# A change to a kernel

A Trainium2 kernel in raw Bass. Each change is traced through the code before it is run; then its result is given, and at the end why.

## The inputs

From the reference program:

~~~python
kernel_name = 'mk_seq_postln_d1_jaxref_r8_97cdf3'
_drawn_inputs = setup_inputs
def setup_inputs(seed: int=0):
    np.random.seed(seed)
    _w = jnp.asarray
    def _L0_attn_setup():
        import jax, jax.numpy as jnp
        import numpy as np
        D = 128
        B, L = (4, 1024)
        EPS = 1e-06
        key = jax.random.key(seed)
        ks = jax.random.split(key, 5)
        scale = 0.02
        X = jax.random.normal(ks[0], (B, L, D), dtype=jnp.float32)
        Wq = jax.random.normal(ks[1], (D, D), dtype=jnp.float32) * scale
        Wk = jax.random.normal(ks[2], (D, D), dtype=jnp.float32) * scale
        Wv = jax.random.normal(ks[3], (D, D), dtype=jnp.float32) * scale
        Wc = jax.random.normal(ks[4], (D, D), dtype=jnp.float32) * scale
        return {'X': X, 'Wq': Wq, 'Wk': Wk, 'Wv': Wv, 'Wc': Wc}
    _L0_attn_in = _L0_attn_setup()
    def _L0_ffn_setup():
        import jax, jax.numpy as jnp
        import numpy as np
        B, S, D, F, E, TOP_K = (4, 256, 128, 512, 8, 2)
        LN_EPS = 1e-05
        key = jax.random.key(seed)
        ks = jax.random.split(key, 4)
        sc = lambda fan_in: 1.0 / np.sqrt(fan_in)
        return {'x': jax.random.normal(ks[0], (B, S, D), jnp.float32), 'W1': jax.random.normal(ks[1], (E, D, F), jnp.float32) * sc(D), 'b1': jnp.zeros((E, F), jnp.float32), 'W2': jax.random.normal(ks[2], (E, F, D), jnp.float32) * sc(F), 'b2': jnp.zeros((E, D), jnp.float32), 'Wr': jax.random.normal(ks[3], (D, E), jnp.float32) * sc(D), 'br': jnp.zeros((E,), jnp.float32), 'gamma': jnp.ones((D,), jnp.float32), 'beta': jnp.zeros((D,), jnp.float32)}
    _L0_ffn_in = _L0_ffn_setup()
    _d = {'L0_attn_X': _L0_attn_in['X'], 'L0_attn_Wq': _L0_attn_in['Wq'], 'L0_attn_Wk': _L0_attn_in['Wk'], 'L0_attn_Wv': _L0_attn_in['Wv'], 'L0_attn_Wc': _L0_attn_in['Wc'], 'L0_ffn_W1': _L0_ffn_in['W1'], 'L0_ffn_b1': _L0_ffn_in['b1'], 'L0_ffn_W2': _L0_ffn_in['W2'], 'L0_ffn_b2': _L0_ffn_in['b2'], 'L0_ffn_Wr': _L0_ffn_in['Wr'], 'L0_ffn_br': _L0_ffn_in['br'], 'L0_ffn_gamma': _L0_ffn_in['gamma'], 'L0_ffn_beta': _L0_ffn_in['beta']}
    _x0 = _d['L0_attn_X']
    _d['L0_attn_X'] = jax.random.normal(jax.random.fold_in(jax.random.key(seed), 1), (8, 256, 128), dtype=_x0.dtype)
    del _x0
    return _d
def setup_inputs(seed=0):
    import zlib
    import numpy as np
    out = dict(_drawn_inputs(seed))
    spreads = {'L0_ffn_b1': (0.0, 0.341),
     'L0_ffn_b2': (0.0, 0.278),
     'L0_ffn_br': (0.0, 0.1),
     'L0_ffn_gamma': (1.0, 0.2),
     'L0_ffn_beta': (0.0, 0.1)}
    factors = {'L0_attn_Wq': 8.0, 'L0_attn_Wk': 8.0, 'L0_attn_Wv': 8.0, 'L0_attn_Wc': 8.0}
    for name, (base, spread) in spreads.items():
        noise = np.random.default_rng([zlib.crc32(name.encode()), seed]).standard_normal(out[name].shape)
        drawn = base * np.exp(spread * noise) if base else spread * noise
        out[name] = jnp.asarray(drawn.astype(out[name].dtype))
    for name, factor in factors.items():
        out[name] = (out[name] * factor).astype(out[name].dtype)
    return out
~~~

## The kernel

This version passes the check below. Parts that the changes do not touch are left out, as marked.

~~~python
import concourse.bass as bass
from concourse import mybir
from contextlib import ExitStack
F32 = mybir.dt.float32
U32 = mybir.dt.uint32
ALU = mybir.AluOpType
ACT = mybir.ActivationFunctionType
AX = mybir.AxisListType
ATTN_EPS = 1e-6
LN_EPS = 1e-5
TOP_K = 2
def attention_free_moe_block(nc, xt_d, x_d, wkvqc_d, w1b_d, w2_d, b2_d, wr_d, rows_d, ident_d, out_d):
    B, S, D = x_d.shape
    E = w1b_d.shape[0]
    NF = w2_d.shape[2] // D
    F = NF * D
    NT = S // 128
    GB = 512 // S
    G, GS = B // GB, GB * S
    P = G + GB - 1
    WARM = 3
# ... lines 22 to 27 stand in the diff
        def psum(name, shape, dt=F32):
            return ctx.enter_context(nc.psum_tensor(name, shape, dt))
        def sem(name):
            return ctx.enter_context(nc.semaphore(name))
        xt = sb("xt", [D, B * S])
# ... lines 33 to 37 left out
        ident = sb("ident", [128, 128])
        ones = sb("ones", [128, S])
# ... lines 40 to 46 stand in the diff
        k_exp = sb("k_exp", [D, B * S])
        v_sb = sb("v_sb", [D, B * S])
        q_tanh = sb("q_tanh", [D, B * S])
        k_sum = [sb(f"k_sum{p}", [D, S]) for p in range(R)]
        k_inv = [sb(f"k_inv{p}", [D, S]) for p in range(R)]
        kv = [sb(f"kv{p}", [D, S]) for p in range(R)]
        kv_sum = [sb(f"kv_sum{p}", [D, S]) for p in range(R)]
        kv_gate = [sb(f"kv_gate{p}", [D, S]) for p in range(R)]
        o_t = [sb(f"o_t{p}", [D, S]) for p in range(R)]
        res1 = [sb(f"res1_{p}", [128, NT, D]) for p in range(R)]
# ... lines 57 to 81 left out
        y = [sb(f"y_{p}", [128, NT, D]) for p in range(2)]
        z = sb("z", [128, NT, D])
# ... lines 84 to 95 stand in the diff
        kvq_ps = [bank[0:3], bank[5:8]]
        first_kvq_ps = [[bank[3][:, 0:S], bank[4][:, 0:S], bank[2][:, 0:S]],
                        [bank[0][:, 0:S], bank[1][:, 0:S], bank[2][:, S:2 * S]]]
        warm_ps = bank[2][:, 0:S]
        attn_ps = bank[3][:, 0:S]
        x1t_ps = bank[4][:, 0:S]
        logit_ps = bank[4][:, S:S + E]
        h_ps = [bank[0:2], bank[5:7]]
        out_ps = [bank[2], bank[7]]
        last_out_ps = [out_ps[0][:, 0:D], h_ps[0][0][:, 0:D]]
        in_k = sem("in_k")
        in_vqc = sem("in_vqc")
        in_xt = [sem(f"in_xt{n}") for n in range(P)]
        in_x = [sem(f"in_x{n}") for n in range(2)]
        in_small = sem("in_small")
        const_ok = sem("const_ok")
# ... lines 112 to 117 left out
        q_tanh_ok = sem("q_tanh_ok")
# ... lines 119 to 122 left out
        kv_gate_ok = sem("kv_gate_ok")
        o_t_ok = sem("o_t_ok")
# ... lines 125 to 135 stand in the diff
        x1t_in_ps = sem("x1t_in_ps")
        x1_t_ok = sem("x1_t_ok")
# ... lines 138 to 150 left out
        w1_in = [sem(f"w1_in{s}") for s in range(R * TOP_K)]
        w2_in = [sem(f"w2_in{s}") for s in range(R * TOP_K)]
        b2_in = [sem(f"b2_in{s}") for s in range(R * TOP_K)]
        h_in_ps = sem("h_in_ps")
        h_ok = sem("h_ok")
        out_in_ps = sem("out_in_ps")
# ... lines 157 to 159 left out
        x1_b2_ok = sem("x1_b2_ok")
        x1_beta_ok = sem("x1_beta_ok")
        y0_ok = sem("y0_ok")
        y_ok = sem("y_ok")
        y_last_ok = sem("y_last_ok")
        z_ok = sem("z_ok")
        zg_ok = sem("zg_ok")
        u_ok = sem("u_ok")
        center_ok = sem("center_ok")
        fin_last_ok = sem("fin_last_ok")
        fin_ok = sem("fin_ok")
        out_dma = [sem(f"out_dma{p}") for p in range(2)]
# ... lines 172 to 177 stand in the diff
                sp.dma_start(xt[:, b * S:(b + 1) * S], xt_d[:, b * S:(b + 1) * S]).then_inc(in_xt[b], 16)
            for g in range(1, G):
                sp.dma_start(xt[:, g * GS:(g + 1) * GS], xt_d[:, g * GS:(g + 1) * GS]
                             ).then_inc(in_xt[pieces(GB * g) - 1], 16)
                if g == 1:
                    sp.dma_start(x_tok[:, 0:GB * NT, :], x_d[0:GB].rearrange("b (j t) d -> t (b j) d", t=128)).then_inc(in_x[0], 16)
# ... lines 184 to 186 left out
            sp.dma_start(x_tok[:, GB * NT:, :], x_d[GB:].rearrange("b (j t) d -> t (b j) d", t=128)).then_inc(in_x[1], 16)
            def fetch(b):
                sp.wait_ge(top_i_ok, b + 1)
                if b >= R:
                    sp.wait_ge(out_in_ps, TOP_K * (b - R + 1))
                    sp.wait_ge(x1_b2_ok, b - R + 1)
# ... lines 193 to 204 left out
            def store(b):
                if b < B - 1:
                    sp.wait_ge(fin_ok, b + 1)
                else:
                    sp.wait_ge(fin_last_ok, 1)
                sp.dma_start(out_d[b, :, :].rearrange("(j t) d -> t j d", t=128),
# ... lines 211 to 219 stand in the diff
        @block.tensor
        def _(pe):
            def project_first(b, n, ready):
                pe.wait_ge(in_xt[b], 16)
                pe.matmul(first_kvq_ps[b][n], wkvqc[:, n * D:(n + 1) * D], xt[:, b * S:(b + 1) * S], start=True,
                          stop=True).then_inc(ready, 1)
            def project(g, n, ready, read):
                if g >= 2:
                    pe.wait_ge(read, pieces(GB * (g - 2) + 1))
                pe.wait_ge(in_xt[pieces(GB * g) - 1], 16)
                pe.matmul(kvq_ps[g % 2][n][:, :], wkvqc[:, n * D:(n + 1) * D], xt[:, g * GS:(g + 1) * GS],
                          start=True, stop=True).then_inc(ready, 1)
# ... lines 232 to 240 left out
            def attn_out(b):
# ... lines 242 to 244 left out
                else:
                    pe.wait_ge(res1_ok, b)
                for t in range(NT):
                    mm = pe.matmul(attn_ps[:, t * D:(t + 1) * D], o_t[b % R][:, t * 128:(t + 1) * 128], wc_half[:, :],
                                   start=True, stop=True)
                mm.then_inc(attn_in_ps, 1)
            def transpose_x1(b):
# ... lines 252 to 256 left out
                for t in range(NT):
                    mm = pe.transpose(x1t_ps[:, t * 128:(t + 1) * 128], x1[b % R][:, t, :], ident[:, :])
                mm.then_inc(x1t_in_ps, 1)
            def router(b):
                pe.wait_ge(x1_t_ok, b + 1)
                pe.matmul(logit_ps, x1_sum[b % R][:, 0:1].to_broadcast([D, 128]), wr[:, :], start=True,
                          stop=True).then_inc(logit_in_ps, 1)
            def up(b, k, chunks=range(NF)):
                s = TOP_K * (b % R) + k
                if 0 in chunks:
                    pe.wait_ge(w1_in[s], 16 * (b // R + 1))
                    if b == 0:
                        pe.wait_ge(v_ok, pieces(GB * (G - 2 + k)))
                    else:
                        pe.wait_ge(h_ok, TOP_K * (b - 1) + k + 1)
                for c in chunks:
                    mm = pe.matmul(h_ps[k][c // 2][:, (c % 2) * S:(c % 2 + 1) * S], w1b[s][:, c * D:(c + 1) * D],
                                   x1_t[b % R][:, :], start=True, stop=True)
                    if c % 2:
                        mm.then_inc(h_in_ps, 1)
            def down(b, k):
                s = TOP_K * (b % R) + k
                pe.wait_ge(w2_in[s], 16 * (b // R + 1))
                pe.wait_ge(h_ok, TOP_K * b + k + 1)
                if k == 0 and b < 2:
                    pe.wait_ge(q_tanh_ok, pieces(GB * (G - 2 + b)))
                if k == 0 and b >= 2:
                    pe.wait_ge(y_ok, b - 1)
                for t in range(NT):
                    for c in range(NF):
                        mm = pe.matmul(out_ps[b % 2][:, k * S + t * D:k * S + (t + 1) * D],
                                       h_t[k][:, c, t * 128:(t + 1) * 128], w2[s][:, c, :],
                                       start=(c == 0), stop=(c == NF - 1))
                mm.then_inc(out_in_ps, 1)
            def down_last(b):
                k = TOP_K - 1
                s = TOP_K * (b % R) + k
                pe.wait_ge(w2_in[s], 16 * (b // R + 1))
                pe.wait_ge(h_ok, TOP_K * (b + 1))
                pe.wait_ge(y_ok, b)
                for t in range(NT):
                    for c in range(NF):
                        mm = pe.matmul(last_out_ps[t], h_t[k][:, c, t * 128:(t + 1) * 128], w2[s][:, c, :],
                                       start=(c == 0), stop=(c == NF - 1))
                    mm.then_inc(last_out_in_ps, 1)
            pe.wait_ge(const_ok, 1)
# ... lines 303 to 310 left out
            pe.wait_ge(q_tanh_ok, 1)
# ... lines 312 to 319 left out
            project_k(3)
            router(0)
# ... lines 322 to 348 stand in the diff
            act.dma_start(wkvqc[:, 0:D], wkvqc_d[:, 0:D]).then_inc(in_k, 16)
            act.dma_start(wkvqc[:, D:4 * D], wkvqc_d[:, D:4 * D]).then_inc(in_vqc, 16)
            def columns_and_source(p, n):
                if p < GB:
                    return slice(p * S, (p + 1) * S), first_kvq_ps[p][n]
                g = p - GB + 1
                return slice(g * GS, (g + 1) * GS), kvq_ps[g % 2][n][:, :]
            def exp_k(p):
                act.wait_ge(k_in_ps, p + 1)
                to, source = columns_and_source(p, 0)
                nc.scalar.activation(k_exp[:, to], source, ACT.Exp).then_inc(k_exp_ok, 1)
            def copy_v(p):
                act.wait_ge(v_in_ps, p + 1)
                to, source = columns_and_source(p, 1)
                nc.scalar.copy(v_sb[:, to], source).then_inc(v_ok, 1)
            def tanh_q(p):
                act.wait_ge(q_in_ps, p + 1)
# ... lines 366 to 379 stand in the diff
                nc.scalar.activation(x1_t[b % R][:, :], x1t_ps, ACT.Identity,
                                     accum_out=x1_sum[b % R][:, :]).then_inc(x1_t_ok, 1)
            def gelu(b, k):
                q = TOP_K * b + k
                if b >= 1:
                    act.wait_ge(out_in_ps, q - 1)
                for c in range(NF):
                    if c % 2 == 0:
                        act.wait_ge(h_in_ps, NF // 2 * q + c // 2 + 1)
# ... lines 389 to 391 left out
            def router_tanh8(b):
                act.wait_ge(neg_half_top_ok, b + 1)
                nc.scalar.activation(th8[b % R][:, :], top[b % R][:, :], ACT.Tanh, bias=neg_half_top[b % R][:, :],
                                     scale=0.5).then_inc(th8_ok, 1)
            def router_tanh2(b):
                act.wait_ge(gap_ok, b + 1)
# ... lines 398 to 407 stand in the diff
                if b >= 2:
                    act.wait_ge(out_dma[b % 2], 16 * (b // 2))
                norm(2, u[b % 2], fin[b % 2], b, fin_ok)
# ... lines 411 to 419 left out
            act.wait_ge(const_ok, 3)
            nc.scalar.activation(gelu_warm[:, :], ones[:, 0:1], ACT.Gelu)
            tanh_q(P - 2)
            copy_v(P - 1)
            norm1(1)
# ... lines 425 to 461 stand in the diff
                return a[:, b * S:(b + 1) * S]
            def sum_keys(b):
                dve.wait_ge(k_exp_ok, pieces(b))
                nc.vector.tensor_tensor_scan(k_sum[b % R][:, :], ones[:, :], cols(k_exp, b), ATTN_EPS, ALU.mult,
                                             ALU.add).then_inc(k_sum_ok, 1)
            def invert_keys(b):
                dve.wait_ge(k_sum_ok, b + 1)
                nc.vector.reciprocal(k_inv[b % R][:, :], k_sum[b % R][:, :]).then_inc(k_inv_ok, 1)
            def sum_kv(b):
                dve.wait_ge(kv_ok, b + 1)
                nc.vector.tensor_tensor_scan(kv_sum[b % R][:, :], ones[:, :], kv[b % R][:, :], 0.0, ALU.mult,
                                             ALU.add).then_inc(kv_sum_ok, 1)
            def gate_kv(b):
                dve.wait_ge(q_tanh_ok, pieces(b))
                dve.wait_ge(kv_sum_ok, b + 1)
                nc.vector.scalar_tensor_tensor(out=kv_gate[b % R][:, :], in0=cols(q_tanh, b), scalar=1.0,
                                               in1=kv_sum[b % R][:, :], op0=ALU.add,
                                               op1=ALU.mult).then_inc(kv_gate_ok, 1)
            def attend(b):
                dve.wait_ge(kv_gate_ok, b + 1)
                dve.wait_ge(k_inv_ok, b + 1)
                nc.vector.tensor_tensor(o_t[b % R][:, :], kv_gate[b % R][:, :], k_inv[b % R][:, :],
                                        ALU.mult).then_inc(o_t_ok, 1)
            def add_x(b):
                dve.wait_ge(attn_in_ps, b + 1)
# ... lines 487 to 504 stand in the diff
                                               op0=ALU.mult, op1=ALU.add).then_inc(logits_ok, 1)
            def sort_logits(b):
                dve.wait_ge(logits_ok, b + 1)
                nc.vector.max(top[b % R][:, :], logits[b % R][:, :]).then_inc(top_ok, 1)
            def find_experts(b):
                dve.wait_ge(top_ok, b + 1)
                nc.vector.max_index(top_i[b % R][:, :], top[b % R][:, :], logits[b % R][:, :]).then_inc(top_i_ok, 1)
            def below_top(b):
                nc.vector.tensor_scalar(neg_half_top[b % R][:, :], top[b % R][:, 0:1], -0.5, None,
                                        ALU.mult).then_inc(neg_half_top_ok, 1)
            def exp_denominator(b):
                dve.wait_ge(th8_ok, b + 1)
                nc.vector.tensor_scalar(den8[b % R][:, :], th8[b % R][:, :], -1.0, 1.0, ALU.mult,
                                        ALU.add).then_inc(den8_ok, 1)
            def exp_inverse(b):
                dve.wait_ge(den8_ok, b + 1)
                nc.vector.reciprocal(inv8[b % R][:, :], den8[b % R][:, :]).then_inc(inv8_ok, 1)
            def exp_gap(b):
                dve.wait_ge(inv8_ok, b + 1)
                nc.vector.tensor_tensor(gap[b % R][:, :], inv8[b % R][:, 0:2], inv8[b % R][:, 1::-1],
                                        ALU.subtract).then_inc(gap_ok, 1)
            def exp_sum(b):
                dve.wait_ge(inv8_ok, b + 1)
                nc.vector.tensor_scalar(exp8[b % R][:, :], inv8[b % R][:, :], 2.0, -float(E), ALU.mult, ALU.add,
                                        accum_out=sum8[b % R][:, :]).then_inc(sum8_ok, 1)
            def exp_sum_inverse(b):
                dve.wait_ge(sum8_ok, b + 1)
                nc.vector.reciprocal(isum8[b % R][:, :], sum8[b % R][:, :]).then_inc(isum8_ok, 1)
            def top_weights(b):
                dve.wait_ge(th2_ok, b + 1)
                nc.vector.tensor_scalar(w_top[b % R][:, :], th2[b % R][:, :], 0.5, 0.5, ALU.mult,
# ... lines 536 to 547 stand in the diff
            def combine_last(b, t):
                dve.wait_ge(y0_ok, b + 1)
# ... lines 550 to 558 stand in the diff
                dve.wait_ge(zg_ok, b + 1)
                nc.vector.tensor_tensor(u[b % 2][:, :, :], zg[:, :, :], x1_beta[b % R][:, :, :],
                                        ALU.add).then_inc(u_ok, 1)
# ... lines 562 to 588 stand in the diff
                                                       scalar=scale[:, t:t + 1],
                                                       in1=x1_beta[b % R][:, t, :], op0=ALU.mult, op1=ALU.add)
# ... lines 591 to 605 stand in the diff
            sum_keys(0)
            invert_keys(0)
            sum_kv(0)
            gate_kv(0)
            attend(0)
            sum_keys(1)
# ... lines 612 to 621 stand in the diff
            dve.wait_ge(in_small, 48)
            add_br(0)
            sum_kv(2)
# ... lines 625 to 731 stand in the diff
            def k_times_v(b):
                pool.wait_ge(k_exp_ok, pieces(b))
                pool.wait_ge(v_ok, pieces(b))
                if b >= R:
# ... lines 736 to 748 stand in the diff
                    s = TOP_K * (b % R) + k
                    pool.wait_ge(b2_in[s], 16 * (b // R + 1))
                    m = nc.gpsimd.tensor_scalar(b2w[k][:, :], b2[s][:, :], w_top[b % R][:, k:k + 1], 1.0, ALU.mult,
                                                ALU.mult)
                m.then_inc(b2w_ok, 1)
                pool.wait_ge(b2w_ok, b + 1)
                nc.gpsimd.tensor_tensor(b2c[:, :], b2w[0][:, :], b2w[1][:, :], ALU.add).then_inc(b2c_ok, 1)
            def add_b2(b):
                pool.wait_ge(b2c_ok, b + 1)
                pool.wait_ge(x1_ok, b + 1)
                nc.gpsimd.tensor_tensor(x1_b2[b % R][:, :, :], x1[b % R][:, :, :],
                                        b2c[:, :].unsqueeze(1).to_broadcast([128, NT, D]), ALU.add
                                        ).then_inc(x1_b2_ok, 1)
            def add_beta(b):
                pool.wait_ge(x1_ok, b + 1)
                nc.gpsimd.tensor_tensor(x1_beta[b % R][:, :, :], x1[b % R][:, :, :],
                                        beta_row.unsqueeze(1).to_broadcast([128, NT, D]), ALU.add
                                        ).then_inc(x1_beta_ok, 1)
            def scale_gamma(b):
                pool.wait_ge(z_ok, b + 1)
                nc.gpsimd.tensor_tensor(zg[:, :, :], z[:, :, :], gamma_row.unsqueeze(1).to_broadcast([128, NT, D]),
                                        ALU.mult).then_inc(zg_ok, 1)
# ... lines 771 to 806 stand in the diff
    from concourse.bass_utils import run_bass_kernel_spmd as _run
    X = _np.asarray(inputs["L0_attn_X"])
    W1, W2 = _np.asarray(inputs["L0_ffn_W1"]), _np.asarray(inputs["L0_ffn_W2"])
    B, S, D = X.shape
    E, _, F = W1.shape
    NF = F // D
# ... lines 813 to 831 left out
~~~

## The check

Each version is built for the chip and then run in the instruction-level simulator with its race detector on. The run must end, and the outputs must be finite and agree with the reference within bounds. A version can fail by a data race, a semaphore race, a deadlock, NaN or inf, wrong values, a read of memory that it has not written, or a refusal by the build. The simulator fills memory that was never written with NaN and refuses most reads of bytes that still belong to an earlier tile.

## Change 1, to the kernel above

~~~diff
--- before.py
+++ after.py
@@ -22,6 +22,7 @@
     R = 4
     assert D == 128 and S == 256 and B % 2 == 0 and B >= 6
     DVE_NORM2 = B - 2
+    GROUP_LAG = (0, 4, 5)
     with ExitStack() as ctx:
         def sb(name, shape, dt=F32):
             return ctx.enter_context(nc.sbuf_tensor(name, shape, dt))
@@ -40,7 +41,7 @@
         gelu_warm = sb("gelu_warm", [128, 1])
         sqrt_warm = sb("sqrt_warm", [128, 1])
         eps_col = sb("eps_col", [128, 1])
-        neg_half = sb("neg_half", [128, NT])
+        neg_half = sb("neg_half", [128, 3, NT])
         br_row = rows[:, 0:E]
         gamma_row = rows[:, E:E + D]
         beta_row = rows[:, E + D:E + 2 * D]
@@ -84,12 +85,13 @@
         zg = sb("zg", [128, NT, D])
         u = [sb(f"u_{p}", [128, NT, D]) for p in range(2)]
         fin = [sb(f"fin{p}", [128, NT, D]) for p in range(2)]
-        stats = [[sb(f"stats{n}_{p}", [128, NT, 6]) for p in range(R)] for n in range(3)]
-        mv = [[sb(f"mv{n}_{p}", [128, NT, 2]) for p in range(R)] for n in range(3)]
-        var_eps = [[sb(f"var_eps{n}_{p}", [128, NT]) for p in range(R)] for n in range(3)]
-        neg_mean = [[sb(f"neg_mean{n}_{p}", [128, NT]) for p in range(R)] for n in range(3)]
-        rstd = [[sb(f"rstd{n}_{p}", [128, NT]) for p in range(R)] for n in range(3)]
-        shift = [[sb(f"shift{n}_{p}", [128, NT]) for p in range(R)] for n in range(3)]
+        stats = [sb(f"stats{p}", [128, 3, NT, 3]) for p in range(R)]
+        var_eps = [sb(f"var_eps{p}", [128, 3, NT]) for p in range(R)]
+        neg_mean = [sb(f"neg_mean{p}", [128, 3, NT]) for p in range(R)]
+        rstd = [sb(f"rstd{p}", [128, 3, NT]) for p in range(R)]
+        shift = [sb(f"shift{p}", [128, 3, NT]) for p in range(R)]
+        last_stats = [sb(f"last_stats{n}", [128, NT, 3]) for n in range(3)]
+        last_neg_mean = [sb(f"last_neg_mean{n}", [128, NT]) for n in range(3)]
         std = [sb(f"std{n}", [128, NT]) for n in range(3)]
         last_rstd = [sb(f"last_rstd{n}", [128, NT]) for n in range(3)]
         bank = [psum(f"bank{n}", [128, 512]) for n in range(8)]
@@ -125,11 +127,11 @@
         attn_in_ps = sem("attn_in_ps")
         res1_ok = sem("res1_ok")
         stats_ok = [sem(f"stats_ok{n}") for n in range(3)]
-        mv_ok = [sem(f"mv_ok{n}") for n in range(3)]
-        neg_mean_ok = [sem(f"neg_mean_ok{n}") for n in range(3)]
-        eps_ok = [sem(f"eps_ok{n}") for n in range(3)]
-        rstd_ok = [sem(f"rstd_ok{n}") for n in range(3)]
-        shift_ok = [sem(f"shift_ok{n}") for n in range(3)]
+        eps_ok = sem("eps_ok")
+        neg_mean_ok = sem("neg_mean_ok")
+        rstd_ok = sem("rstd_ok")
+        shift_ok = sem("shift_ok")
+        last_neg_mean_ok = [sem(f"last_neg_mean_ok{n}") for n in range(3)]
         std_ok = [sem(f"std_ok{n}") for n in range(3)]
         last_rstd_ok = [sem(f"last_rstd_ok{n}") for n in range(3)]
         x1_ok = sem("x1_ok")
@@ -172,6 +174,9 @@
         block = ctx.enter_context(nc.Block())
         def pieces(b):
             return b + 1 if b < GB else b // GB + GB
+        def members(g):
+            own = [(n, g - GROUP_LAG[n]) for n in range(3)]
+            return [(n, b) for n, b in own if 0 <= b < (B if n == 0 else B - 1)]
         @block.sync
         def _(sp):
             for b in range(GB):
@@ -211,9 +216,9 @@
                              fin[b % 2][:, :, :]).then_inc(out_dma[b % 2], 16)
             for b in range(B):
                 fetch(b)
-                if b >= 3:
-                    store(b - 3)
-            for b in range(B - 3, B):
+                if b >= 5:
+                    store(b - 5)
+            for b in range(B - 5, B):
                 store(b)
             for p in range(2):
                 sp.wait_ge(out_dma[p], 16 * (B // 2))
@@ -322,27 +327,24 @@
             attn_out(1)
             project_q(2)
             project_v(3)
-            attn_out(2)
             project_q(3)
             transpose_x1(1)
-            up(0, 0, range(0, NF // 2))
             router(1)
-            up(0, 0, range(NF // 2, NF))
-            for b in range(B):
-                if 0 < b and b + 2 < B:
-                    transpose_x1(b + 2)
-                up(b, 1)
-                if b == 0:
-                    transpose_x1(b + 2)
+            for b in range(-1, B):
+                if b >= 0:
+                    up(b, 1)
                 if b + 3 < B:
                     attn_out(b + 3)
-                down(b, 0)
-                if b + 2 < B:
-                    router(b + 2)
+                if b >= 0:
+                    down(b, 0)
                 if b + 1 < B:
                     up(b + 1, 0)
-                if b < B - 1:
+                if b + 3 < B:
+                    transpose_x1(b + 3)
+                if 0 <= b < B - 1:
                     down(b, 1)
+                if b + 3 < B:
+                    router(b + 3)
             down_last(B - 1)
         @block.scalar
         def _(act):
@@ -366,14 +368,16 @@
                 to, source = columns_and_source(p, 2)
                 nc.scalar.activation(q_tanh[:, to], source, ACT.Tanh, scale=0.5).then_inc(q_tanh_ok, 1)
             def norm(n, src, dst, b, done):
-                act.wait_ge(shift_ok[n], b + 1)
+                g = b + GROUP_LAG[n]
+                act.wait_ge(shift_ok, g + 1)
                 for t in range(NT):
-                    a = nc.scalar.activation(dst[:, t, :], src[:, t, :], ACT.Identity, bias=shift[n][b % R][:, t:t + 1],
-                                             scale=rstd[n][b % R][:, t:t + 1])
+                    a = nc.scalar.activation(dst[:, t, :], src[:, t, :], ACT.Identity,
+                                             bias=shift[g % R][:, n, t:t + 1], scale=rstd[g % R][:, n, t:t + 1])
                 a.then_inc(done, 1)
             def norm1(b):
                 if b >= R:
                     act.wait_ge(x1_beta_ok, b - R + 1)
+                    act.wait_ge(x1_b2_ok, b - R + 1)
                 norm(0, res1[b % R], x1[b % R], b, x1_ok)
             def evacuate_x1t(b):
                 act.wait_ge(x1t_in_ps, b + 1)
@@ -398,10 +402,10 @@
                 act.wait_ge(isum8_ok, b + 1)
                 nc.scalar.activation(th2[b % R][:, :], gap[b % R][:, :], ACT.Tanh,
                                      scale=isum8[b % R][:, :]).then_inc(th2_ok, 1)
-            def root(n, b):
-                act.wait_ge(mv_ok[n], NT * (b + 1))
-                nc.scalar.activation(std[n][:, :], mv[n][b % R][:, :, 1], ACT.Sqrt, bias=eps_col[:, :]
-                                     ).then_inc(std_ok[n], 1)
+            def root(n):
+                act.wait_ge(stats_ok[n], B)
+                nc.scalar.activation(std[n][:, :], last_stats[n][:, :, 2], ACT.Sqrt, bias=eps_col[:, :],
+                                     scale=1.0 / D).then_inc(std_ok[n], 1)
             def norm2(b):
                 norm(1, y[b % 2], z, b, z_ok)
             def norm3(b):
@@ -425,37 +429,27 @@
             tanh_q(P - 1)
             evacuate_x1t(1)
             router_tanh8(0)
-            gelu(0, 0)
-            norm1(2)
-            router_tanh8(1)
-            for b in range(B + 1):
-                if 0 < b and b + 2 < B:
-                    evacuate_x1t(b + 2)
-                if b == B - 1:
-                    router_tanh2(b)
-                if b < B:
+            for b in range(-1, B + 1):
+                if 0 <= b < B:
                     gelu(b, 1)
-                if 1 < b < B - 1:
-                    norm3(b - 2)
-                if b == 0:
-                    evacuate_x1t(b + 2)
-                if b < B - 1:
-                    router_tanh2(b)
-                if 0 < b and b - 1 < DVE_NORM2:
-                    norm2(b - 1)
-                if b > 1 and b == B - 1:
-                    norm3(b - 2)
-                    nc.scalar.activation(sqrt_warm[:, :], ones[:, 0:1], ACT.Sqrt)
-                if b == B:
-                    root(1, b - 1)
-                    norm3(b - 2)
-                    root(2, b - 1)
+                if b + 2 < B:
+                    router_tanh8(b + 2)
+                if b + 1 < B:
+                    router_tanh2(b + 1)
                 if b + 3 < B:
                     norm1(b + 3)
                 if b + 1 < B:
                     gelu(b + 1, 0)
-                if b + 2 < B:
-                    router_tanh8(b + 2)
+                if b + 3 < B:
+                    evacuate_x1t(b + 3)
+                if 1 <= b and b - 1 < DVE_NORM2:
+                    norm2(b - 1)
+                if b >= 2:
+                    norm3(b - 2)
+                if b == B - 1:
+                    nc.scalar.activation(sqrt_warm[:, :], ones[:, 0:1], ACT.Sqrt)
+            root(1)
+            root(2)
         @block.vector
         def _(dve):
             def cols(a, b):
@@ -487,18 +481,21 @@
                 dve.wait_ge(in_x[0 if b < GB else 1], 16)
                 nc.vector.tensor_tensor(res1[b % R][:, :, :], attn_ps.rearrange("p (j d) -> p j d", d=D),
                                         x_tok[:, b * NT:(b + 1) * NT, :], ALU.add).then_inc(res1_ok, 1)
-            def tile_stats(n, src, b, ready):
-                dve.wait_ge(ready, b + 1)
-                for t in range(NT):
-                    nc.vector.bn_stats(stats[n][b % R][:, t, :], src[:, t, :]).then_inc(stats_ok[n], 1)
-            def aggregate(n, b):
-                for t in range(NT):
-                    dve.wait_ge(stats_ok[n], NT * b + t + 1)
-                    nc.vector.bn_aggr(mv[n][b % R][:, t, :], stats[n][b % R][:, t, :]).then_inc(mv_ok[n], 1)
-            def prepare_norm(n, b):
-                dve.wait_ge(mv_ok[n], NT * (b + 1))
-                nc.vector.tensor_scalar(var_eps[n][b % R][:, :], mv[n][b % R][:, :, 1], LN_EPS, None, ALU.add).then_inc(eps_ok[n], 1)
-                negate_mean(n, b)
+            def pair_stats(n, src, b, ready, count):
+                dve.wait_ge(ready, count)
+                g = b + GROUP_LAG[n]
+                to = last_stats[n][:, :, :] if n > 0 and b == B - 1 else stats[g % R][:, n, :, :]
+                nc.vector.bn_stats(to.rearrange("p t s -> p (t s)"),
+                                   src[:, :, :].rearrange("p t d -> p d t")).then_inc(stats_ok[n], 1)
+            def prepare_norms(g):
+                own = members(g)
+                first, end = own[0][0], own[-1][0] + 1
+                for n, b in own:
+                    dve.wait_ge(stats_ok[n], b + 1)
+                nc.vector.tensor_scalar(var_eps[g % R][:, first:end, :], stats[g % R][:, first:end, :, 2], 1.0 / D, LN_EPS,
+                                        ALU.mult, ALU.add).then_inc(eps_ok, 1)
+                nc.vector.tensor_scalar(neg_mean[g % R][:, first:end, :], stats[g % R][:, first:end, :, 1], -1.0, None,
+                                        ALU.mult).then_inc(neg_mean_ok, 1)
             def add_br(b):
                 dve.wait_ge(logit_in_ps, b + 1)
                 nc.vector.scalar_tensor_tensor(out=logits[b % R][:, :], in0=logit_ps, scalar=1.0 / S, in1=br_row,
@@ -536,12 +533,13 @@
                                         ALU.add).then_inc(w_top_ok, 1)
             def combine_first(b):
                 dve.wait_ge(x1_b2_ok, b + 1)
-                dve.wait_ge(out_in_ps, TOP_K * (b + 1) if b < B - 1 else TOP_K * b + 1)
+                dve.wait_ge(out_in_ps, TOP_K * b + 1)
                 nc.vector.scalar_tensor_tensor(out=y0[:, :, :], in0=expert_out(b, 0), scalar=w_top[b % R][:, 0:1],
                                                in1=x1_b2[b % R][:, :, :], op0=ALU.mult,
                                                op1=ALU.add).then_inc(y0_ok, 1)
             def combine_second(b):
                 dve.wait_ge(y0_ok, b + 1)
+                dve.wait_ge(out_in_ps, TOP_K * (b + 1))
                 nc.vector.scalar_tensor_tensor(out=y[b % 2][:, :, :], in0=expert_out(b, 1),
                                                scalar=w_top[b % R][:, 1:2], in1=y0[:, :, :], op0=ALU.mult,
                                                op1=ALU.add).then_inc(y_ok, 1)
@@ -550,9 +548,6 @@
                 dve.wait_ge(last_out_in_ps, t + 1)
                 nc.vector.scalar_tensor_tensor(out=y[b % 2][:, t, :], in0=last_out_ps[t], scalar=w_top[b % R][:, 1:2],
                                                in1=y0[:, t, :], op0=ALU.mult, op1=ALU.add).then_inc(y_last_ok, 1)
-            def stats_last(b, t):
-                dve.wait_ge(y_last_ok, t + 1)
-                nc.vector.bn_stats(stats[1][b % R][:, t, :], y[b % 2][:, t, :]).then_inc(stats_ok[1], 1)
             def expert_out(b, k):
                 return out_ps[b % 2][:, k * S:(k + 1) * S].rearrange("p (j d) -> p j d", d=D)
             def add_x1(b):
@@ -562,27 +557,34 @@
             def invert_root(n):
                 dve.wait_ge(std_ok[n], 1)
                 nc.vector.reciprocal(last_rstd[n][:, :], std[n][:, :]).then_inc(last_rstd_ok[n], 1)
-            def negate_mean(n, b):
-                nc.vector.tensor_scalar(neg_mean[n][b % R][:, :], mv[n][b % R][:, :, 0], -1.0, None,
-                                        ALU.mult).then_inc(neg_mean_ok[n], 1)
-            def center_last(b):
-                dve.wait_ge(neg_mean_ok[1], b + 1)
+            def negate_last_mean(n):
+                dve.wait_ge(stats_ok[n], B)
+                nc.vector.tensor_scalar(last_neg_mean[n][:, :], last_stats[n][:, :, 1], -1.0, None,
+                                        ALU.mult).then_inc(last_neg_mean_ok[n], 1)
+            def center(b):
+                g = b + GROUP_LAG[1]
+                if b < B - 1:
+                    dve.wait_ge(neg_mean_ok, g + 1)
+                    minus = neg_mean[g % R][:, 1, :]
+                else:
+                    dve.wait_ge(last_neg_mean_ok[1], 1)
+                    minus = last_neg_mean[1][:, :]
                 for t in range(NT):
                     if b == B - 1 and t == 1:
                         invert_root(1)
-                    c = nc.vector.scalar_tensor_tensor(out=z[:, t, :], in0=y[b % 2][:, t, :],
-                                                       scalar=neg_mean[1][b % R][:, t:t + 1], in1=gamma_row,
-                                                       op0=ALU.add, op1=ALU.mult)
+                    c = nc.vector.scalar_tensor_tensor(out=z[:, t, :], in0=y[b % 2][:, t, :], scalar=minus[:, t:t + 1],
+                                                       in1=gamma_row, op0=ALU.add, op1=ALU.mult)
                 c.then_inc(center_ok, 1)
-            def scale_last(b):
+            def scale_center(b):
                 dve.wait_ge(center_ok, b - DVE_NORM2 + 1)
                 dve.wait_ge(x1_beta_ok, b + 1)
+                g = b + GROUP_LAG[1]
                 if b < B - 1:
-                    dve.wait_ge(rstd_ok[1], b + 1)
-                    scale = rstd[1][b % R]
+                    dve.wait_ge(rstd_ok, g + 1)
+                    scale = rstd[g % R][:, 1, :]
                 else:
                     dve.wait_ge(last_rstd_ok[1], 1)
-                    scale = last_rstd[1]
+                    scale = last_rstd[1][:, :]
                 dve.wait_ge(fin_ok, b - 1)
                 for t in range(NT):
                     c = nc.vector.scalar_tensor_tensor(out=u[b % 2][:, t, :], in0=z[:, t, :],
@@ -591,15 +593,15 @@
                 c.then_inc(u_ok, 1)
             def finish_last(b):
                 dve.wait_ge(last_rstd_ok[2], 1)
-                dve.wait_ge(neg_mean_ok[2], b + 1)
+                dve.wait_ge(last_neg_mean_ok[2], 1)
                 dve.wait_ge(out_dma[b % 2], 16 * (b // 2))
                 for t in range(NT):
-                    c = nc.vector.tensor_scalar(fin[b % 2][:, t, :], u[b % 2][:, t, :], neg_mean[2][b % R][:, t:t + 1],
+                    c = nc.vector.tensor_scalar(fin[b % 2][:, t, :], u[b % 2][:, t, :], last_neg_mean[2][:, t:t + 1],
                                                 last_rstd[2][:, t:t + 1], ALU.add, ALU.mult)
                 c.then_inc(fin_last_ok, 1)
             nc.vector.memset(ones[:, :], 1.0).then_inc(const_ok, 1)
             nc.vector.memset(eps_col[:, :], LN_EPS).then_inc(const_ok, 1)
-            nc.vector.memset(neg_half[:, :], -0.5).then_inc(const_ok, 1)
+            nc.vector.memset(neg_half[:, :, :], -0.5).then_inc(const_ok, 1)
             dve.wait_ge(in_vqc, 16)
             nc.vector.tensor_scalar(wc_half[:, :], wkvqc[:, 3 * D:4 * D], 0.5, None, ALU.mult).then_inc(wc_ok, 1)
             dve.wait_ge(const_ok, 3)
@@ -612,10 +614,9 @@
             sum_kv(1)
             sum_keys(2)
             add_x(0)
-            tile_stats(0, res1[0], 0, res1_ok)
-            aggregate(0, 0)
-            prepare_norm(0, 0)
+            pair_stats(0, res1[0], 0, res1_ok, 1)
             gate_kv(1)
+            prepare_norms(0)
             invert_keys(1)
             attend(1)
             invert_keys(2)
@@ -625,107 +626,70 @@
             sort_logits(0)
             add_x(1)
             find_experts(0)
-            tile_stats(0, res1[1], 1, res1_ok)
+            pair_stats(0, res1[1], 1, res1_ok, 2)
             gate_kv(2)
-            aggregate(0, 1)
             below_top(0)
-            prepare_norm(0, 1)
+            prepare_norms(1)
             attend(2)
-            sum_kv(3)
-            sum_keys(3)
-            add_x(2)
-            tile_stats(0, res1[2], 2, res1_ok)
-            aggregate(0, 2)
-            gate_kv(3)
-            prepare_norm(0, 2)
-            sum_keys(4)
             exp_denominator(0)
-            add_br(1)
             exp_inverse(0)
-            sort_logits(1)
             exp_gap(0)
-            find_experts(1)
-            below_top(1)
             exp_sum(0)
-            invert_keys(3)
-            attend(3)
-            for b in range(B + 1):
-                last, now, soon, attn, far = b - 1, b, b + 2, b + 3, b + 4
-                if now == B - 1:
-                    exp_sum_inverse(now)
-                if b > 0:
-                    combine_first(last)
-                if now < B - 1:
-                    exp_sum_inverse(now)
-                if now == B - 1:
-                    top_weights(now)
-                if 0 < b < B:
+            exp_sum_inverse(0)
+            for b in range(-1, B):
+                last, older, soon, attn, far = b - 1, b - 2, b + 2, b + 3, b + 4
+                if last >= 0:
                     combine_second(last)
-                if 0 < b < B:
-                    tile_stats(1, y[last % 2], last, y_ok)
-                    aggregate(1, last)
-                if 0 < b and far < B:
-                    sum_keys(far)
-                if now == B:
-                    combine_last(last, 0)
-                    stats_last(last, 0)
-                    tile_stats(2, u[(last - 1) % 2], last - 1, u_ok)
-                    combine_last(last, 1)
-                    aggregate(2, last - 1)
-                    stats_last(last, 1)
-                    aggregate(1, last)
-                    prepare_norm(2, last - 1)
-                if 0 < b < B:
-                    prepare_norm(1, last)
-                if now == B:
-                    dve.wait_ge(mv_ok[1], NT * B)
-                    negate_mean(1, last)
+                    pair_stats(1, y[last % 2], last, y_ok, last + 1)
+                if soon < B:
+                    add_br(soon)
+                    sort_logits(soon)
+                    find_experts(soon)
+                    below_top(soon)
+                if older >= 0:
+                    add_x1(older)
+                    pair_stats(2, u[older % 2], older, u_ok, older + 1)
                 if attn < B:
                     add_x(attn)
-                if attn < B:
-                    tile_stats(0, res1[attn % R], attn, res1_ok)
-                    aggregate(0, attn)
-                if now < B - 1:
-                    top_weights(now)
-                if attn < B:
-                    prepare_norm(0, attn)
+                    pair_stats(0, res1[attn % R], attn, res1_ok, attn + 1)
+                prepare_norms(b + 3)
+                if b + 1 < B:
+                    top_weights(b + 1)
+                if far < B:
+                    sum_keys(far)
+                if soon < B:
+                    exp_denominator(soon)
                 if far < B:
                     invert_keys(far)
                 if soon < B:
-                    add_br(soon)
+                    exp_inverse(soon)
                 if far < B:
                     sum_kv(far)
                 if soon < B:
-                    sort_logits(soon)
-                if b + 1 < B:
-                    exp_denominator(b + 1)
-                if soon < B:
-                    find_experts(soon)
-                    below_top(soon)
-                if 0 < b and last < DVE_NORM2:
-                    add_x1(last)
-                if last >= DVE_NORM2:
-                    center_last(last)
-                    scale_last(last)
-                if b + 1 < B:
-                    exp_inverse(b + 1)
+                    exp_gap(soon)
+                    exp_sum(soon)
                 if far < B:
                     gate_kv(far)
-                if 0 < b != B - 1:
-                    tile_stats(2, u[last % 2], last, u_ok)
-                    aggregate(2, last)
-                if b + 1 < B:
-                    exp_gap(b + 1)
+                if last == DVE_NORM2:
+                    center(last)
+                    scale_center(last)
+                if b >= 0:
+                    combine_first(b)
+                if soon < B:
+                    exp_sum_inverse(soon)
                 if far < B:
                     attend(far)
-                if 0 < b < B - 1:
-                    prepare_norm(2, last)
-                if now == B:
-                    dve.wait_ge(mv_ok[2], NT * B)
-                    negate_mean(2, last)
-                    invert_root(2)
-                if b + 1 < B:
-                    exp_sum(b + 1)
+            pair_stats(2, u[(B - 2) % 2], B - 2, u_ok, B - 1)
+            prepare_norms(B - 2 + GROUP_LAG[2])
+            for t in range(NT):
+                combine_last(B - 1, t)
+            pair_stats(1, y[(B - 1) % 2], B - 1, y_last_ok, NT)
+            negate_last_mean(1)
+            center(B - 1)
+            scale_center(B - 1)
+            pair_stats(2, u[(B - 1) % 2], B - 1, u_ok, B)
+            negate_last_mean(2)
+            invert_root(2)
             finish_last(B - 1)
         @block.gpsimd
         def _(pool):
@@ -736,13 +700,16 @@
                     pool.wait_ge(kv_sum_ok, b - R + 1)
                 nc.gpsimd.tensor_tensor(kv[b % R][:, :], k_exp[:, b * S:(b + 1) * S], v_sb[:, b * S:(b + 1) * S],
                                         ALU.mult).then_inc(kv_ok, 1)
-            def rsqrt(n, b):
-                pool.wait_ge(eps_ok[n], b + 1)
-                nc.gpsimd.tensor_tensor(rstd[n][b % R][:, :], var_eps[n][b % R][:, :], neg_half[:, :], ALU.pow).then_inc(rstd_ok[n], 1)
-                pool.wait_ge(neg_mean_ok[n], b + 1)
-                pool.wait_ge(rstd_ok[n], b + 1)
-                nc.gpsimd.tensor_tensor(shift[n][b % R][:, :], neg_mean[n][b % R][:, :], rstd[n][b % R][:, :],
-                                        ALU.mult).then_inc(shift_ok[n], 1)
+            def rsqrt(g):
+                own = members(g)
+                first, end = own[0][0], own[-1][0] + 1
+                pool.wait_ge(eps_ok, g + 1)
+                nc.gpsimd.tensor_tensor(rstd[g % R][:, first:end, :], var_eps[g % R][:, first:end, :],
+                                        neg_half[:, first:end, :], ALU.pow).then_inc(rstd_ok, 1)
+                pool.wait_ge(neg_mean_ok, g + 1)
+                pool.wait_ge(rstd_ok, g + 1)
+                nc.gpsimd.tensor_tensor(shift[g % R][:, first:end, :], neg_mean[g % R][:, first:end, :],
+                                        rstd[g % R][:, first:end, :], ALU.mult).then_inc(shift_ok, 1)
             def weigh_b2(b):
                 pool.wait_ge(w_top_ok, b + 1)
                 for k in range(TOP_K):
@@ -771,36 +738,21 @@
             k_times_v(0)
             k_times_v(1)
             pool.wait_ge(const_ok, 3)
-            rsqrt(0, 0)
+            rsqrt(0)
             k_times_v(2)
-            k_times_v(3)
-            rsqrt(0, 1)
+            rsqrt(1)
             pool.wait_ge(in_small, 48)
-            rsqrt(0, 2)
-            for b in range(B + 1):
+            for b in range(-1, B + 1):
+                if b >= 2 and b - 2 < DVE_NORM2:
+                    scale_gamma(b - 2)
+                if b + 1 < B:
+                    add_beta(b + 1)
                 if b + 4 < B:
                     k_times_v(b + 4)
-                if b == B - 1:
-                    weigh_b2(b)
-                if 0 < b < B:
-                    rsqrt(1, b - 1)
-                if b == B - 1:
-                    add_b2(b)
-                if b < B - 1:
-                    add_beta(b)
-                if 0 < b and b - 1 < DVE_NORM2:
-                    scale_gamma(b - 1)
-                if b + 3 < B:
-                    rsqrt(0, b + 3)
-                if b < B - 1:
-                    weigh_b2(b)
-                    add_b2(b)
-                if b == B - 1:
-                    add_beta(b)
-                if b == B:
-                    rsqrt(2, b - 2)
-                if 0 < b < B - 1:
-                    rsqrt(2, b - 1)
+                rsqrt(b + 3)
+                if b + 1 < B:
+                    weigh_b2(b + 1)
+                    add_b2(b + 1)
 def kernel(**inputs):
     import numpy as _np
     import concourse.bacc as _bacc
~~~

### Trace

**Step 1. The diff in order.**
- Constants and buffers: `GROUP_LAG = (0, 4, 5)` is added. `neg_half` becomes [128,3,NT]. `stats`, `var_eps`, `neg_mean`, `rstd`, `shift` become R slots of [128,3,NT(,3)]. `last_stats` and `last_neg_mean` are new; `mv` is gone.
- Semaphores: `mv_ok` goes. `eps_ok`, `neg_mean_ok`, `rstd_ok`, `shift_ok` become single, counted by group g. `last_neg_mean_ok` is new. `members(g)` is new.
- SP: `store` lags `fetch` by 5 instead of 3.
- PE: the loop runs from b = -1, with `attn_out`, `transpose_x1`, `router` all at b+3.
- ACT: `norm` reads group slots, `root` reads `last_stats`, and the loop is reordered.
- DVE: `pair_stats` (one `bn_stats` for both tiles), `prepare_norms`, `combine_first` waits `TOP_K * b + 1`, `combine_second` gains `TOP_K * (b + 1)`, `center`, `scale_center`, and a new loop order.
- Pool: `rsqrt(g)` for a group, with a new loop order.

**Step 2. Sizes and groups.** B=8, S=256, D=128, NT=2, GB=2, G=4, P=5, R=4, DVE_NORM2=6. `members(0..3)` holds n=0 only. `members(4)` = (0,4),(1,0); `members(5)` = (0,5),(1,1),(2,0); `members(8)` = (1,4),(2,3); `members(10)` = (1,6),(2,5); `members(11)` = (2,6). All are contiguous in n, so `first:end` covers written entries only. DVE calls `prepare_norms` for 0, 1, then 2..10 in the loop, then 11. Pool calls `rsqrt` for 0, 1, then 2..11. The counts agree.

**Step 3. Are the stats written before they are read, and with what meaning?** In trip b the calls use g = (b-1)+4, (b-2)+5 and b+3, all b+3, and `prepare_norms(b + 3)` follows with `dve.wait_ge(stats_ok[n], b + 1)`. The source `p t d -> p d t` interleaves the two tiles, so even elements are t=0 and odd are t=1. Six outputs as two triples, with column 1 a mean and column 2 a sum of squares scaled by 1/D, are consistent with a split into even and odd elements; the Trainium skill does not say what the layout is. Nothing printed contradicts it.

**Step 4. Single buffers z and zg.** `norm2(b)` writes z after `shift_ok` b+5. Pool runs `scale_gamma(b-1)` at the top of trip b+1, before `rsqrt(b+4)`, so the z read is over. `add_x1(b-1)` in DVE trip b+1 precedes `prepare_norms(b+4)`, which leads to `z_ok` and then `scale_gamma(b)`; zg is safe. `center(6)` comes after `add_x1(5)` has seen `zg_ok` 6.

**Step 5. x1_beta, y, u, fin.** `add_beta(4)` is in Pool trip 3, after `rsqrt(5)` of trip 2. That waited `eps_ok` 6, issued after `add_x1(0)` in DVE trip 2. `combine_second(b)` rewrites `y[b % 2]` in trip b+1, after `add_x1(b-2)` in trip b, which implies `norm2(b-2)` ended. For u, `norm3(b-2)` is issued on ACT before `norm2(b)`, and `scale_center` waits `fin_ok` b-1: 5, then 6. `norm3` waits `out_dma`, and `finish_last(7)` waits 48 on parity 1, which stores 1, 3, 5 give.

**Step 6. Can the queues lock?** `norm3(2)` in ACT trip 4 needs `store(0)`, behind `fetch(5)`, which needs `find_experts(5)` (DVE trip 3) and `out_in_ps` 4 (PE trip 1). `norm3(4)` in trip 6 needs `store(2)` behind `fetch(7)`: DVE trip 5 and `out_in_ps` 8, PE trip 3. PE `transpose_x1(b+3)` needs `norm1(b+3)`, issued on ACT before `gelu(b+1,0)`, whose `out_in_ps` 2b+1 comes from `down(b,0)`, already issued. At the tail `root(1)` waits `stats_ok[1]` 8, given by the last `pair_stats(1, ...)`; before it `norm3(6)` needs `shift_ok` 12, from group 11. No cycle appears.

**Step 7. Bank 4.** `add_br` reads `logit_ps` while `transpose_x1` writes the same bank. Is `add_br(b+3)` over before `transpose_x1(b+4)`? The transpose's input is `norm1(b+4)`, fed by `prepare_norms(b+4)` in DVE trip b+1, issued after `add_br(b+3)` of that trip. Its own waits (lines 252 to 256) are left out. The ordering holds through the input dependence if the transpose waits for x1.

**Step 8. The output banks.** `out_ps = [bank[2], bank[7]]`, and `down(b, k)` writes `out_ps[b % 2][:, k * S + t * D:...]`. With S=256 fp32, k=0 fills the first 1 KiB and k=1 the second 1 KiB of the same 2 KiB bank, on all 128 partitions. The old `combine_first(b)` waited `TOP_K * (b + 1)` for b < 7, so both downs had ended. Now it waits `TOP_K * b + 1`: only `down(b, 0)`.

Take b=0. PE trip 0 issues `up(0,1)`, `attn_out(3)`, `down(0,0)` (`out_in_ps` 1), `up(1,0)`, `transpose_x1(3)`, `down(0,1)`. DVE's `combine_first(0)`, near the end of trip 0, waits `x1_b2_ok` 1 and `out_in_ps` 1, then reads bank 2 columns 0:256. `down(0,1)` waits only `w2_in` and `h_ok` 2, then writes bank 2 columns 256:512.

**Step 9. Does some other chain order these two?** From PE to DVE: before `combine_first(0)`, trip 0 waits on `router(2)`, `attn_out(3)`, `th8_ok` 3, `th2_ok` 2 and Pool products. None needs `down(0,1)`. From DVE to PE: `transpose_x1(3)` depends on `prepare_norms(3)`, issued before `combine_first(0)` in DVE order, so it proves nothing about that read. `y_ok` is waited only for k=0 and only by `down(2,0)`. The pair is unordered. The same holds for b=3 on bank 7 and b=6 on bank 2.

For b=7 the split is safe: `last_out_ps` puts the second expert in banks 2 and 0, while the first stays in bank 7. That placement is absent for b < 7.

**Step 10. Is disjointness of columns enough?** The Trainium skill's PSUM page says a TensorE write and a VectorE read in one bank × quadrant at once collide even at disjoint columns, and asks for guards by bank, not by address. Values are otherwise intact: `start=True` clears bits, not data.

**Step 11. Weighing.** Grouping, slot reuse, last-block handling and queue order trace through. What remains is the unordered read of `out_ps[b % 2]` in `combine_first` against `down(b, 1)` in the same bank, present from b=0 through b=6. The forecast is a PSUM bank conflict reported as a race. The remaining doubt is whether the check sees same-bank accesses at disjoint columns, or only when they meet in time.

Verdict before the run: it fails with a data race (chance of passing: 17 in 100).

### Result

The version failed with a data race.

~~~text
PsumBankConflict: PSUM bank conflict (core 0): DVE READ(bank2) and the earlier PE WRITE(bank2) both use PSUM bank 2, partitions 0-31, and nothing orders them: the earlier instruction is PE instruction #65 and engine DVE is only synchronized with PE instructions through #51.
Prior Instruction I-601 :  PE Matmult out=[dt.float32@bank2_set+384:[[512, 128], [1, 128]]] in=[dt.float32@w2_1_set+384:[[512, 128], [1, 128]], dt.float32@h_t1_set+896:[[1024, 128], [1, 128]]] start_tensor_calc=False stop_tensor_calc=True tile_size=(128, 128) tile_position=(0, 0)  update:S[out_in_ps]++1
Current Instruction I-1306 : DVE TensorScalarPtr wait:S[out_in_ps]>=1 out=[dt.float32@y0_set:[[256, 128], [1, 256]]] in=[dt.float32@bank2_set:[[512, 128], [1, 256]], dt.float32@w_top0_set:[[2, 128], [1, 1]], dt.float32@x1_b2_0_set:[[256, 128], [1, 256]]] op0=AluOpType.mult reverse0=False op1=AluOpType.add reverse1=False apply_transpose=False is_tensor_scalar_addr=False is_scalar_tensor_tensor=True is_tensor_tensor_scan=False negate_second_output=False  update:S[y0_ok]++1
~~~

## Trying a fix

Steps 8 and 9 already found this fault. `combine_first(0)`, I-1306, waits only `out_in_ps>=1` and reads bank 2; its engine, DVE, knows PE only through #51. I-601, PE #65, is from `down(0, 1)`, writing at +384. The read must follow both downs for b < 7, while the last block's separate placement permits the shorter wait.

~~~diff
--- before.py
+++ after.py
@@ -534,5 +534,5 @@
             def combine_first(b):
                 dve.wait_ge(x1_b2_ok, b + 1)
-                dve.wait_ge(out_in_ps, TOP_K * b + 1)
+                dve.wait_ge(out_in_ps, TOP_K * (b + 1) if b < B - 1 else TOP_K * b + 1)
                 nc.vector.scalar_tensor_tensor(out=y0[:, :, :], in0=expert_out(b, 0), scalar=w_top[b % R][:, 0:1],
                                                in1=x1_b2[b % R][:, :, :], op0=ALU.mult,
~~~

Count 2(b+1) is reached only by `down(b, 1)`, so the read follows every write into its bank, and `y_ok` holds back the next reuse. The new risk is a deadlock: PE puts `transpose_x1(b + 3)` before that down, but its input comes from `prepare_norms(b + 3)`, which DVE issues before `combine_first(b)`. No cycle appears. Hidden by the first stop may be the interleaved `bn_stats` layout or a left-out wait. Chance of passing: 84 in 100.

The patched version passed the check.

The run confirms that waiting for both downs ends the report and that the check finds no second fault or deadlock behind it; the patched version was not run on a chip. The patch cures the fault by real order. It gives up one part of the change: for b < 7 `combine_first(b)` no longer starts after `down(b, 0)` alone, and the added wait in `combine_second` now repeats a count already met. The grouped norms and the new loop orders stay.

## Why change 1 failed

The rule is in the message and, as step 10 says, on the Trainium skill's PSUM page: accesses by two engines to one bank and quadrant must be ordered, even at disjoint columns. Whichever columns are read, each matmul into that bank and quadrant must therefore be ordered with the read: either before it, as by the count that the reader waits for, or after it, as by a wait for the read that PE has already passed. `down(b, 1)` does not wait for the read, so here the count has to cover it. Before the change, the wait of `combine_first` for `TOP_K * (b + 1)` when b < B - 1 did this for the same layout.

On a chip (not run) the skill page gives `PSUM_COLLISION`, status 1004 and mostly wrong reads whenever the two overlap in time. Nothing in the failing version prevents that overlap.

The trace in hindsight. Steps 8 to 10 decided it, and their conclusion holds: the weakened count, the shared bank, and the absence of any chain from `down(0, 1)` to the read. One sentence of step 9 is too narrow: `down(2, 0)` is the waiter only for the count `y_ok` 1. Every `down(b, 0)` with b >= 2 waits `y_ok`, and so does `down_last`, for k=1. None of these waits comes before `down(0, 1)`, so the conclusion stands. The doubt in step 11, whether the check sees disjoint columns, is settled: it does, and it objects to missing order. Step 3 rested on an inference about the `bn_stats` layout, and step 7 on left-out waits in `transpose_x1`. The failing run settles neither, but the patched version keeps both unchanged and meets the check, which says nothing about the chip.

To carry over. When a wait on a PSUM producer is lowered so that a reader starts after the first of two matmul groups, check which bank and quadrants the later group writes. If they are the ones being read, disjoint columns do not separate the TensorE write from the VectorE read; one of the two has to wait for the other.
